# A change to a kernel

A Trainium2 kernel in raw Bass. Each change is traced through the code before it is run; then its result is given, and at the end why.

## The inputs

From the reference program:

~~~python
kernel_name = 'mk_sandwich_d2_jaxref_r8_5852d9'
~~~

The reference program's inputs, by name, type and shape:

~~~text
L0_attn_x: float32 [4, 512, 256]
L0_attn_Wq: float32 [256, 2048]
L0_attn_Wk: float32 [256, 2048]
L0_attn_Wv: float32 [256, 2048]
L0_attn_Wo: float32 [2048, 256]
L0_attn_betas: float32 [1, 16, 1, 128]
L0_ffn_router_w: float32 [8, 256]
L0_ffn_w_gate_up: float32 [8, 256, 1024]
L0_ffn_w_down: float32 [8, 512, 256]
L0_ffn_shared_gate_up: float32 [256, 1024]
L0_ffn_shared_down: float32 [512, 256]
L1_attn_Wq: float32 [256, 256]
L1_attn_Wk: float32 [256, 256]
L1_attn_Wv: float32 [256, 256]
L1_attn_Wo: float32 [256, 256]
L1_ffn_weight: float32 [256, 256]
L1_ffn_scale_weight: float32 [256]
L1_ffn_bias: float32 [256]
~~~

## The kernel

This version passes the check below. Parts that the changes do not touch are left out, as marked.

~~~python
from contextlib import ExitStack
import concourse.bass as bass
from concourse import mybir
P = 128
B, S, D = 4, 512, 256
H, DK, SEG = 16, 128, 64
NSEG = S // SEG
NJ = S // P
NT = B * NJ
DC = D // P
MEM = DK + 1
EPS = 1e-5
# ... lines 13 to 18 stand in the diff
MASKED = -1e30
ALU = mybir.AluOpType
ACT = mybir.ActivationFunctionType
AX = mybir.AxisListType
F32 = mybir.dt.float32
ds = bass.ds
# ... lines 25 to 29 left out
def plan_banks():
# ... lines 31 to 46 left out
    used, turn, bank = [0] * 4, {}, {}
    for n in range(-1, H + 1):
        for at, name in enumerate(full):
            kind = name[0]
# ... lines 51 to 61 left out
class Body:
# ... lines 63 to 65 left out
        self.par = first % 2
# ... lines 67 to 69 left out
    def count(self, per_body, c=0):
# ... lines 71 to 79 left out
def sandwich(nc, dram, out):
    with ExitStack() as ctx:
# ... lines 82 to 85 left out
        def sems(name, n):
            return [sem(f"{name}{i}") for i in range(n)]
# ... lines 88 to 90 left out
        ident = sb("ident", [P, P])
# ... lines 92 to 94 left out
        stats = sb("stats", [P, NT, 6])
# ... lines 96 to 98 left out
        minushalf = sb("minushalf", [P, NJ])
# ... lines 100 to 106 left out
        Y = sb("Y", [P, H, D])
# ... lines 108 to 139 left out
        x1 = carve(NT, D)
        wgu = carve(E + 1, DC, 2 * F)
        wdn = carve(E + 1, FC, D)
        shared = carve(NT, D)
# ... lines 144 to 148 left out
        yj = carve(2, D)
# ... lines 150 to 160 left out
        before = carve(NT, E)
# ... lines 162 to 175 left out
        lnst = carve(4, 6)
        lnm = carve(LNS * 4, 2)
        lnv = carve(LNS * 4)
        lnr = carve(LNS * 4)
# ... lines 180 to 187 left out
        x3 = carve(2, NJ, D)
        xn3 = carve(2, NJ, D)
# ... lines 190 to 194 left out
        lnout = carve(2, NJ, D)
# ... lines 196 to 198 left out
        x2_d = nc.dram_tensor("residual", [B * S, D], F32).ap()
# ... lines 200 to 226 left out
        mem_copied = sems("mem_copied", 2)
        read_done = sems("read_done", 2)
        rden_ready = sems("rden_ready", 2)
        fromm_ready = sems("fromm_ready", 2)
        delta_ready = sems("delta_ready", 2)
# ... lines 232 to 241 left out
        experts_loaded = sem("experts_loaded")
        post_consts = sem("post_consts")
        ln_step = sem("ln_step")
        ln_var = sem("ln_var")
        ln_rstd = sem("ln_rstd")
        x1_ready = sem("x1_ready")
# ... lines 248 to 250 left out
        xrow_ready = sem("xrow_ready")
        x_turned = sem("x_turned")
        xj_copied = sem("xj_copied")
        x_used = sem("x_used")
# ... lines 255 to 266 left out
        down_done = sem("down_done")
        y_out = sem("y_out")
        x2_stored = sem("x2_stored")
        xn2_ready = sem("xn2_ready")
        x2_turned = sem("x2_turned")
        x2T_copied = sem("x2T_copied")
        o_done = sem("o_done")
        o_used = sem("o_used")
        x3_ready = sem("x3_ready")
        xn3_ready = sem("xn3_ready")
        t3_done = sem("t3_done")
        x3T_copied = sem("x3T_copied")
        f_done = sem("f_done")
        f_used = sem("f_used")
        x4_ready = sem("x4_ready")
        kv_step = sem("kv_step")
# ... lines 283 to 289 stand in the diff
        vh_done = sems("vh_done", 2)
        x4_stored = sems("x4_stored", 2)
        by_head = "b (i h r) d -> h (b i) r d"
        x_h = dram["L0_attn_x"].rearrange(by_head, h=H, r=4)
        x2_h = x2_d.rearrange("(g h r) d -> h g r d", h=H, r=4)
# ... lines 295 to 301 stand in the diff
        def sigma_places(m, b, qk):
            pairs = sqk[:, m, b].rearrange("p s c -> p (s c)").rearrange("p (j x) -> p j x", j=NJ)
            if qk:
                return pairs[:, :, SEG:3 * SEG]
# ... lines 306 to 309 left out
        def bodies(eng, body):
            body(Body(-1))
            body(Body(0))
            with eng.Fori(0, (H - 2) // 2) as turn:
# ... lines 314 to 318 left out
        def _(sp):
            for b in range(B):
                sp.dma_start(xin[:, b], x_v[b]).then_inc(loaded_x[b], 16)
            sp.wait_ge(consts, 12)
            xs_t = xs_d.rearrange("(t p) d -> p t d", p=P)
            sp.dma_start(xs_t[:, 0:NT], Y[:]).then_inc(xs_zeroed, 16)
            sp.dma_start(xs_t[:, NT:JOBS], Y[:, 0:JOBS - NT]).then_inc(xs_zeroed, 16)
            sp.dma_start(braw, beta_v.partition_broadcast(P)).then_inc(loaded_beta, 16)
            def load_w(g, par):
                for c in range(3):
                    sp.dma_start(wqkv[:, par, c], w_v[c][:, :, ds(g * DK, DK)]).then_inc(w_loaded[par], 16)
            load_w(0, 0)
            load_w(1, 1)
            sp.dma_start(wo, wo_v).then_inc(wo_loaded, 16)
            def load_next(g, par):
                sp.wait_ge(proj_done, g - 1)
# ... lines 335 to 338 left out
            sp.wait_ge(attn_done, 1)
            for t in range(NT):
                sp.dma_start(x1[:, t], x_h[t]).then_inc(x1_loaded[t // 4], 16)
            sp.dma_start(rwraw[0:E, :], dram["L0_ffn_router_w"]).then_inc(small_loaded, 16)
            sp.dma_start(bias, dram["L1_ffn_bias"].partition_broadcast(P)).then_inc(small_loaded, 16)
            with nc.allow_non_contiguous_dma("256 numbers"):
                sp.dma_start(wscale, dram["L1_ffn_scale_weight"].rearrange("(c p) -> p c", p=P)).then_inc(small_loaded, 16)
            for w, name in enumerate(["L1_attn_Wq", "L1_attn_Wk", "L1_attn_Wv", "L1_attn_Wo", "L1_ffn_weight"]):
                sp.dma_start(l1raw[:, w], dram[name].rearrange("(c p) n -> p c n", p=P)).then_inc(l1_loaded, 16)
            sp.dma_start(wgu[:, E], dram["L0_ffn_shared_gate_up"].rearrange("(c p) n -> p c n", p=P)).then_inc(shared_loaded, 16)
            sp.dma_start(wdn[:, E], dram["L0_ffn_shared_down"].rearrange("(c p) n -> p c n", p=P)).then_inc(shared_loaded, 16)
            for e in range(E):
                sp.dma_start(wgu[:, e], dram["L0_ffn_w_gate_up"][e].rearrange("(c p) n -> p c n", p=P)).then_inc(experts_loaded, 16)
                sp.dma_start(wdn[:, e], dram["L0_ffn_w_down"][e].rearrange("(c p) n -> p c n", p=P)).then_inc(experts_loaded, 16)
            sp.wait_ge(xs_scattered, 16 * NT)
            def load_rows(j, par):
                sp.wait_ge(x_turned, j + ROUTED - 1)
                sp.dma_start(xrow[:, par], xs_d[ds(j * P, P), :]).then_inc(xs_loaded[par], 16)
            with sp.Fori(0, JOBS // 2) as pair:
# ... lines 358 to 366 stand in the diff
            out_v = out.rearrange("b (j p) d -> b p j d", p=P)
            for b in range(2):
                sp.dma_start(x2n[:, b], x2_v[b]).then_inc(x2n_loaded[b], 16)
            for b in range(B):
                sp.wait_ge(x4_ready, b + 1)
                sp.dma_start(out_v[b], x4[:, b % 2]).then_inc(x4_stored[b % 2], 16)
                if b + 2 < B:
                    sp.dma_start(x2n[:, b % 2], x2_v[b + 2]).then_inc(x2n_loaded[b % 2], 16)
            for par in range(2):
                sp.wait_ge(x4_stored[par], 16 * (B // 2))
        @block.gpsimd
        def _(pool):
            pool.memset(ident[:], 0.0).then_inc(consts, 1)
# ... lines 380 to 382 left out
            pool.memset(minushalf[:], -0.5).then_inc(consts, 1)
            pool.memset(delta[:], 1.0).then_inc(consts, 1)
            pool.memset(Y[:], 0.0).then_inc(consts, 1)
# ... lines 386 to 396 left out
            for b in range(B):
                pool.wait_ge(x_var, b + 1)
                pool.tensor_tensor(rstd[:, b * NJ:(b + 1) * NJ], vareps[:, b * NJ:(b + 1) * NJ], minushalf[:],
                                   ALU.pow).then_inc(x_rstd, 1)
            def body(n):
                if not n.heads_on:
                    return
                for b in range(B):
                    for qk in range(2):
                        t = 2 * b + qk
                        pool.wait_ge(raw_ready, n.count(2 * B, 2 * B + t + 1))
                        if n.first >= 0 or t >= 2:
                            pool.wait_ge(sigma_done, n.count(2 * B, 2 * B + t - 1))
                        pool.tensor_tensor(plus1[:, t % 2], raw[:, qk, b], seed_r[:, 0, DK:MEM].to_broadcast([P, S]),
                                           ALU.add).then_inc(plus1_done, 1)
# ... lines 412 to 418 left out
            pool.iota(jobi.bitcast(mybir.dt.int32), [[1, JOBS + 1]], base=0, channel_multiplier=0).then_inc(post_consts, 1)
            pool.wait_ge(post_consts, 5)
            pool.tensor_copy(down8, chosen[:, 0:E].bitcast(mybir.dt.int32)).then_inc(post_consts, 1)
            pool.tensor_copy(jobno, jobi.bitcast(mybir.dt.int32)).then_inc(post_consts, 1)
# ... lines 423 to 433 stand in the diff
                pool.wait_ge(xs_ready, t + 1)
# ... lines 435 to 441 stand in the diff
                store_y(pair * 2 + 1, 1)
            store_y(JOBS - 1, 0)
            pool.wait_ge(y_stored[0], 16 * ((JOBS + 1) // 2))
            pool.wait_ge(y_stored[1], 16 * (JOBS // 2))
# ... lines 446 to 453 stand in the diff
            for b in range(B):
                dve.wait_ge(loaded_x[b], 16)
                for j in range(NJ):
                    dve.bn_stats(stats[:, b * NJ + j], xin[:, b, j]).then_inc(x_stats, 1)
                for j in range(NJ):
                    t = b * NJ + j
                    dve.wait_ge(x_stats, NJ * 2 * b + j + 1)
                    dve.bn_aggr(mv[:, t], stats[:, t]).then_inc(x_stats, 1)
                dve.wait_ge(x_stats, NJ * 2 * (b + 1))
                dve.tensor_scalar(vareps[:, b * NJ:(b + 1) * NJ], mv[:, b * NJ:(b + 1) * NJ, 1], EPS, None,
                                  ALU.add).then_inc(x_var, 1)
            for b in range(B):
                dve.wait_ge(x_rstd, b + 1)
                for j in range(NJ):
                    t = b * NJ + j
                    dve.tensor_scalar(xnorm[:, b, j], xin[:, b, j], mv[:, t, 0:1], rstd[:, t:t + 1],
                                      ALU.subtract, ALU.mult).then_inc(x_normed, 1)
            dve.wait_ge(beta_e, 1)
            dve.tensor_scalar(b1, b1, 1.0, None, ALU.add).then_inc(beta_step, 1)
# ... lines 473 to 476 left out
            def combine(n, j, back):
# ... lines 478 to 480 left out
                for r in range(2):
                    dve.wait_ge(fromm_ready[r], n.count(NSEG, 2 * j + 2 - NSEG * back))
                dve.wait_ge(rinv_ready, n.count(B, B - B * back))
# ... lines 484 to 491 left out
            def deltas(n, i):
                o, k = own(i), own(i + 1)
                for r in range(2):
                    dve.wait_ge(read_done[r], n.count(NSEG, i + 1))
# ... lines 496 to 498 left out
                    dve.wait_ge(rden_ready[r], n.count(NSEG, i + 1))
# ... lines 500 to 505 left out
            def scores_shift(n, b):
# ... lines 507 to 509 left out
                dve.tensor_tensor(sm[:, b % 2], w, mask[:].unsqueeze(1).to_broadcast([P, NJ, SEG]),
                                  ALU.add).then_inc(freed[n.BANK[name]], 1)
                dve.wait_ge(freed[n.BANK[name]], n.turn(name) + 1)
                dve.tensor_reduce(rowmax[:, b % 2], sm[:, b % 2], AX.X, ALU.max).then_inc(max_ready, 1)
                dve.wait_ge(max_ready, n.count(B, B + b + 1))
                dve.tensor_tensor(sm[:, b % 2], sm[:, b % 2],
                                  rowmax[:, b % 2].unsqueeze(2).to_broadcast([P, NJ, SEG]),
                                  ALU.subtract).then_inc(score_shifted, 1)
            def row_sums(n, b):
                dve.wait_ge(probs_ready, n.count(B, B + b + 1))
                dve.tensor_reduce(rowsum[:, b], pbd[:, b], AX.X, ALU.add).then_inc(sum_ready, 1)
                dve.wait_ge(sum_ready, n.count(B, B + b + 1))
                dve.reciprocal(rinv[:, 1 - n.par, b], rowsum[:, b]).then_inc(rinv_ready, 1)
            def values(n, b):
# ... lines 524 to 527 left out
                dve.tensor_tensor(vb[:, 1 - n.par, b], w, bB[:, ds(g * P, P)].unsqueeze(1).to_broadcast([P, NJ, P]),
                                  ALU.mult).then_inc(vb_ready, 1)
                dve.wait_ge(vb_ready, n.count(B, B + b + 1))
                dve.tensor_tensor(v1[:, 1 - n.par, b], w, vb[:, 1 - n.par, b], ALU.subtract).then_inc(freed[n.BANK[name]], 1)
            def sigmas(n, b):
                for qk in range(2):
# ... lines 534 to 536 left out
                    dve.wait_ge(plus1_done, n.count(2 * B, 2 * B + t + 1))
# ... lines 538 to 542 left out
            def body(n):
                for i in range(NSEG):
                    if i % 2 == 0:
                        if i == 0 and n.tail:
                            combine(n, NJ - 1, 1)
                        elif i and n.chain:
# ... lines 549 to 558 left out
                        if n.heads_on and SUM_AT[b] == i:
                            row_sums(n, b)
                    for b in range(B):
                        if n.heads_on and QK_AT[b] == i:
# ... lines 563 to 605 stand in the diff
            dve.wait_ge(small_loaded, 48)
            for c in range(DC):
                dve.tensor_scalar(l1raw[:, 4, c], l1raw[:, 4, c], wscale[:, c:c + 1], None, ALU.mult).then_inc(wscaled, 1)
            def norm_row(u, t, par):
                if not (isinstance(u, int) and u < 2):
                    dve.wait_ge(x_turned, u - 1)
                dve.tensor_scalar(xrow[:, par], x1[:, ds(t, 1)].rearrange("p a d -> p (a d)"),
                                  lnm[:, ds(t + 4 * NJ, 1), 0], lnr[:, ds(t + 4 * NJ, 1)],
                                  ALU.subtract, ALU.mult).then_inc(xrow_ready, 1)
            def top(t, par):
                dve.wait_ge(x_used, t + 1)
                dve.tensor_copy(logit[:, ds(t, 1)].rearrange("p a e -> p (a e)"),
                                mflat[par][:, 0:E]).then_inc(logit_copied, 1)
            norm_row(0, 0, 0)
            for t in range(2):
                norm_row(t + 1, t + 1, (t + 1) % 2)
                top(t, t % 2)
            with dve.Fori(1, NT // 2 - 1) as pair:
# ... lines 624 to 662 left out
            chain(dve.tensor_tensor_scan(ends, ones[:, 0:E], tilesf, 0.0, ALU.mult, ALU.add))
            chain(dve.tensor_tensor(starts, ends, tilesf, ALU.subtract))
            chain(dve.tensor_scalar(starts, starts, float(P), None, ALU.mult))
            chain(dve.tensor_tensor(running, running, wide(starts, NT, 2), ALU.add))
            chain(dve.tensor_tensor(before, mflat[0][:, 0:NT * E].rearrange("p (t e) -> p t e", e=E),
                                    running.rearrange("p e t -> p t e"), ALU.add))
            chain(dve.tensor_tensor(before, before, onehot, ALU.mult))
            chain(dve.tensor_reduce(posf, before, AX.X, ALU.add))
            chain(dve.tensor_copy(posi, posf))
            for t in range(NT):
                dve.tensor_scalar(Y[:, t], x1[:, t], lnm[:, 4 * NJ + t, 0:1], gate[:, t:t + 1],
                                  ALU.subtract, ALU.mult).then_inc(xs_ready, 1)
            chain(dve.tensor_tensor(later, jobno.unsqueeze(2).to_broadcast([P, JOBS + 1, E]), wide(ends, JOBS + 1, 1),
                                    ALU.is_ge))
            chain(dve.tensor_reduce(jobe, later, AX.X, ALU.add))
            chain(dve.tensor_scalar(jobi.bitcast(mybir.dt.int32), jobe, float(E - 1), None, ALU.min))
            def hidden(n, par):
# ... lines 680 to 705 stand in the diff
                dve.wait_ge(qkv_done[e], 3 * b + 3)
                qb, kb, vbk = (work[0:3] if e == 0 else [work[3], flat[0], flat[1]])
                dve.tensor_tensor(kv[:, e], kbuf[:, e], vbk[:, 0:S], ALU.mult).then_inc(kv_step, 1)
                dve.wait_ge(kv_step, 2 * (2 * b + e) + 1)
                dve.tensor_tensor_scan(kvt[:, e], ones[:, 0:1].to_broadcast([P, S]), kv[:, e], 0.0,
                                       ALU.mult, ALU.add).then_inc(kv_step, 1)
                dve.wait_ge(kv_step, 2 * (2 * b + e) + 2)
                dve.scalar_tensor_tensor(out=vh[:, b % 2, e], in0=kvt[:, e], scalar=DENOM, in1=qb[:, 0:S],
                                         op0=ALU.mult, op1=ALU.mult).then_inc(vh_done[e], 1)
            running_sums(0, 0)
            running_sums(0, 1)
# ... lines 717 to 744 stand in the diff
                for jj in range(2):
                    dve.wait_ge(f_done, 2 * b + jj + 1)
# ... lines 747 to 754 stand in the diff
                dve.tensor_tensor(x4[:, m], lnout[:, m], x3[:, m], ALU.add).then_inc(x4_ready, 1)
        @block.scalar
        def _(act):
            act.wait_ge(loaded_beta, 16)
            act.activation(b1, braw, ACT.Exp, scale=-1.0).then_inc(beta_e, 1)
            for b in range(B):
                for c in range(DC):
                    g = b * DC + c
                    act.wait_ge(xT_written[g % 4], g // 4 + 1)
                    act.copy(xT[:, c, b], work[g % 4][:]).then_inc(xT_copied, 1)
            act.wait_ge(consts, 12)
            def copy_out(n, name, dst):
# ... lines 767 to 771 left out
                act.copy(dst, w).then_inc(freed[k], 1)
            def project_copies(n, b):
                for qk in range(2):
# ... lines 775 to 777 left out
                    act.copy(raw[:, qk, b], work[k][:]).then_inc(raw_ready, 1)
                    act.activation(sigma_places(1 - n.par, b, qk), like(work[k][:], qk), ACT.Exp)\
                        .then_inc(freed[k], 1)
            def from_memory(n, i):
                o = own(i)
                for r in range(2):
                    act.wait_ge(rden_ready[r], n.count(NSEG, i + 1))
# ... lines 785 to 789 left out
            def mem_copy(n, i):
                for r in range(2):
                    act.wait_ge(mem_written[r], n.count(NSEG, i + 2))
                    act.copy(mem[:, 2 * r:2 * r + 2, 0:MEM], memp[r][:, :, 0:MEM]).then_inc(mem_copied[r], 1)
            def body(n):
                m = 1 - n.par
                for i in range(NSEG):
# ... lines 797 to 820 left out
                    for b in range(B):
                        if n.heads_on and SC_AT[b] == i:
                            act.wait_ge(score_shifted, n.count(B, B + b + 1))
# ... lines 824 to 833 left out
            act.copy(rowmax[:, 0], rowmax[:, 1]).then_inc(attn_done, 1)
            act.wait_ge(attn_done, 1)
            for w in range(5):
                act.wait_ge(l1_turned, w + 1)
                to = wqkvT[:, w] if w < 3 else wofT[:, w - 3]
                act.copy(to.rearrange("p c d -> p (c d)"), work[w % 4][:]).then_inc(l1_copied, 1)
            act.wait_ge(l1_turned, 6)
            act.copy(rwT.rearrange("p c e -> p (c e)"), work[1][:, 0:DC * E]).then_inc(l1_copied, 1)
            def row_turned(u, par):
                act.wait_ge(x_turned, u + 1)
                if not (isinstance(u, int) and u < 2):
                    act.wait_ge(x_used, u - 1)
                act.copy(xj[:, par], flat[par][:, 0:D]).then_inc(xj_copied, 1)
            for u in range(2):
                row_turned(u, u % 2)
            with act.Fori(1, NT // 2) as pair:
                for par in range(2):
                    row_turned(pair * 2 + par, par)
            row_turned(SHARED, 0)
            act.wait_ge(top_done, 1)
            act.activation(gate, toplogit, ACT.Exp, scale=-1.0).then_inc(gate_exp, 1)
            def silu(n, par):
                act.wait_ge(x_used, n + NT + 1)
                act.activation(sgate[:, par], work[2 * par][:], ACT.Silu).then_inc(silu_done, 1)
# ... lines 858 to 891 stand in the diff
            with act.Fori(1, (JOBS - 1) // 2 - 1) as pair:
# ... lines 893 to 913 stand in the diff
            keys(0, 0)
            keys(0, 1)
            for b in range(B):
                if b + 1 < B:
                    keys(b + 1, 0)
                for jj in range(2):
                    act.wait_ge(t3_done, 2 * b + jj + 1)
                    act.copy(x3T[:, b % 2, 2 * jj:2 * jj + 2].rearrange("p j d -> p (j d)"),
                             mflat[jj][:, 0:2 * D]).then_inc(x3T_copied, 1)
# ... lines 923 to 925 left out
        def _(pe):
            pe.wait_ge(consts, 12)
            for b in range(B):
                pe.wait_ge(x_normed, NJ * (b + 1))
                for c in range(DC):
                    g = b * DC + c
# ... lines 932 to 936 left out
            pe.wait_ge(xT_copied, DC * B)
# ... lines 938 to 946 left out
            def project_qk(n, b):
                m = 1 - n.par
                for qk in range(2):
                    w, done = into(n, ("qk"[qk], b))
# ... lines 951 to 954 left out
                    ins.then_inc(done, 1)
# ... lines 956 to 958 left out
            def project_v(n, b):
                m = 1 - n.par
                w, done = into(n, ("V", b))
# ... lines 962 to 965 left out
                ins.then_inc(done, 1)
            def turn_keys(n, b):
                m = 1 - n.par
                pe.wait_ge(sigma_done, n.count(2 * B, 2 * B + 2 * b + 2))
                w, done = into(n, ("sk", b))
# ... lines 971 to 974 left out
            def scores(n, b):
                consumed(n, ("k", b))
                w, done = into(n, ("sc", b))
# ... lines 978 to 982 left out
            def turn_probs(n, b):
                pe.wait_ge(probs_ready, n.count(B, B + b + 1))
                w, done = into(n, ("PT", b))
# ... lines 986 to 990 left out
            def probs_values(n, j):
                w, done = into(n, ("PV", j))
# ... lines 993 to 995 left out
            def turn_att(n, j, back):
                pe.wait_ge(att_ready, n.count(NJ, j + 1 - NJ * back))
                consumed(n, ("PV", j), back)
                w, done = into(n, ("attT", j))
# ... lines 1000 to 1002 left out
            def project_out(n):
# ... lines 1004 to 1006 left out
                w, done = into(n, ("Wo",))
# ... lines 1008 to 1066 left out
            for w in range(5):
                if w == 4:
                    pe.wait_ge(wscaled, DC)
                    pe.wait_ge(l1_copied, 1)
                for c in range(DC):
                    for r in range(DC):
                        ins = pe.transpose(work[w % 4][:, c * D + r * P:c * D + (r + 1) * P],
                                           l1raw[:, w, r, c * P:(c + 1) * P], ident[:])
# ... lines 1075 to 1077 left out
            for c in range(DC):
                ins = pe.transpose(work[1][:, c * E:(c + 1) * E], rwraw[0:E, c * P:(c + 1) * P], ident[0:E, 0:E])
            ins.then_inc(l1_turned, 1)
            pe.wait_ge(l1_copied, 6)
            def turn_row(u, par):
                if not (isinstance(u, int) and u < 2):
                    pe.wait_ge(xj_copied, u - 1)
                for c in range(DC):
# ... lines 1086 to 1092 stand in the diff
                if not (isinstance(t, int) and t < 2):
                    pe.wait_ge(logit_copied, t - 1)
                for c in range(DC):
                    ins = pe.matmul(mflat[par][:, 0:E], xj[:, par, c * P:(c + 1) * P], rwT[:, c], start=(c == 0),
                                    stop=(c == DC - 1))
                ins.then_inc(x_used, 1)
            turn_norm(0, 0)
            for t in range(2):
                turn_norm(t + 1, (t + 1) % 2)
                logits(t, t % 2)
            with pe.Fori(1, NT // 2 - 1) as pair:
                for par in range(2):
                    turn_norm(pair * 2 + (par + 1), 1 - par)
                    logits(pair * 2 + par, par)
            for t in range(NT - 2, NT):
                turn_norm(t + 1, (t + 1) % 2)
                logits(t, t % 2)
            def gate_up(n, par, e):
                pe.wait_ge(xj_copied, n + NT + 1)
                if not (isinstance(n, int) and n < 2):
                    pe.wait_ge(h_ready, n - 1)
                for half in range(2):
                    for c in range(DC):
                        ins = pe.matmul(work[2 * par + half][:], xj[:, par, c * P:(c + 1) * P],
                                        wgu[:, e, c, half * F:(half + 1) * F] if isinstance(e, int) else
                                        wgu_flat[:, ds(e * (DC * 2 * F) + (c * 2 * F + half * F), F)],
                                        start=(c == 0), stop=(c == DC - 1))
                ins.then_inc(x_used, 1)
            def turn_hidden(n, par):
                pe.wait_ge(h_ready, n + 1)
                if not (isinstance(n, int) and n == 0):
                    pe.wait_ge(hT_copied, n)
                for k in range(FC):
                    ins = pe.transpose(mflat[0][:, k * P:(k + 1) * P], hrow[:, par, k * P:(k + 1) * P], ident[:])
                ins.then_inc(hT_turned, 1)
            def down(n, par, e):
                pe.wait_ge(hT_copied, n + 1)
                if not (isinstance(n, int) and n == 0):
                    pe.wait_ge(y_out, n)
                for k in range(FC):
                    ins = pe.matmul(mflat[1][:, 0:D], hcol[:, par, k * P:(k + 1) * P],
                                    wdn[:, e, k] if isinstance(e, int) else
                                    wdn_flat[:, ds(e * (FC * D) + k * D, D)],
                                    start=(k == 0), stop=(k == FC - 1))
                ins.then_inc(down_done, 1)
# ... lines 1138 to 1140 left out
            gate_up(0, 0, E)
            turn_norm(SHARED + 1, 1)
# ... lines 1143 to 1145 left out
            pe.matmul(mflat[0][:, 0:NT * E], tri, hot, start=True, stop=True).then_inc(ranks_done, 1)
            pe.matmul(mflat[1][:, 0:NT * E], ones, hot, start=True, stop=True).then_inc(ranks_done, 1)
            pe.wait_ge(xs_ready, 1)
            def shared_tile(n, par):
                turn_hidden(n - 1, par)
                gate_up(n, 1 - par, E)
                down(n - 1, par, E)
# ... lines 1153 to 1201 stand in the diff
                    pe.wait_ge(vh_done[e], b)
                for w in (1, 2, 0):
                    for c in range(DC):
# ... lines 1205 to 1211 stand in the diff
            for b in range(B):
                m = b % 2
                for e in range(2):
                    pe.wait_ge(vh_done[e], b + 1)
                for jj in range(2):
                    if b:
                        pe.wait_ge(f_used, 2 * b)
                    for x in range(2):
                        for e in range(2):
                            j = 2 * jj + x
                            ins = pe.matmul(mflat[jj][:, x * D:(x + 1) * D], vh[:, m, e, j * P:(j + 1) * P], wofT[:, 0, e],
# ... lines 1223 to 1226 left out
                for jj in range(2):
                    pe.wait_ge(xn3_ready, NJ * b + 2 * jj + 2)
                    pe.wait_ge(o_used, NJ * b + 2 * jj + 2)
# ... lines 1230 to 1262 left out
~~~

## The check

Each version is built for the chip and then run in the instruction-level simulator with its race detector on. The run must end, and the outputs must be finite and agree with the reference within bounds. A version can fail by a data race, a semaphore race, a deadlock, NaN or inf, wrong values, a read of memory that it has not written, or a refusal by the build. The simulator fills memory that was never written with NaN and refuses most reads of bytes that still belong to an earlier tile.

## Change 1, to the kernel above

~~~diff
--- before.py
+++ after.py
@@ -13,6 +13,9 @@
 E, F = 8, 512
 FC = F // P
 JOBS = NT + E - 1
+EARLY = NT // 2
+LATE = EARLY + JOBS
+NJOBS = NT + JOBS
 LNS = 4 * NJ + 3 * B
 DENOM = float(D) ** 0.5 / S
 SCALE = float(DK) ** -0.5
@@ -283,7 +286,7 @@
         x1_loaded = sems("x1_loaded", NJ)
         xs_loaded = sems("xs_loaded", 2)
         y_stored = sems("y_stored", 2)
-        y_gathered = sems("y_gathered", NJ)
+        y_gathered = sems("y_gathered", NT // 2)
         x2n_loaded = sems("x2n_loaded", 2)
         k_copied = sems("k_copied", 2)
         qkv_done = sems("qkv_done", 2)
@@ -295,7 +298,16 @@
         flat = [readp[r][:].rearrange("p a c -> p (a c)") for r in range(2)]
         mflat = [memp[r][:].rearrange("p a c -> p (a c)") for r in range(2)]
         posi = pos.bitcast(mybir.dt.uint32)
-        SHARED, ROUTED = NT, 2 * NT
+        SHARED, ROUTED = NT, NT + EARLY
+        X2_LAG = 4
+        def late_groups():
+            for i in range(NT // 2 + 1):
+                if i:
+                    yield "x2", i - 1
+                if i < NT // 2:
+                    yield "moe", i
+        def slot(kind, p):
+            return {"moe": 2 * NT, "x2": 3 * NT}[kind] + 2 * p
         block = ctx.enter_context(nc.Block())
         def own(i):
             return slice(SEG * (i % 2), SEG * (i % 2) + SEG)
@@ -358,9 +370,9 @@
                 load_rows(pair * 2, 0)
                 load_rows(pair * 2 + 1, 1)
             load_rows(JOBS - 1, 0)
-            for g in range(NJ):
-                sp.wait_ge(x1_ready, NJ + g + 1)
-                for t in range(4 * g, 4 * g + 4):
+            for p in range(NT // 2):
+                sp.wait_ge(x1_ready, NJ + p + 1)
+                for t in (2 * p, 2 * p + 1):
                     sp.dma_start(x2_h[t], x1[:, t]).then_inc(x2_stored, 16)
             sp.wait_ge(x2_stored, 16 * NT)
             x2_v = x2_d.rearrange("(b j p) d -> b p j d", j=NJ, p=P)
@@ -423,11 +435,12 @@
             pool.memset(resets[:, :, 0], 0.0).then_inc(post_consts, 1)
             pool.affine_select(out=tri, in_=tri, compare_op=ALU.is_ge, fill=0.0, base=-1,
                                pattern=[[1, P]], channel_multiplier=-1).then_inc(post_consts, 1)
-            def rstds(k):
-                pool.wait_ge(ln_var, k + 1)
-                pool.tensor_tensor(lnr[:, 4 * k:4 * k + 4], lnv[:, 4 * k:4 * k + 4], minushalf[:],
-                                   ALU.pow).then_inc(ln_rstd, 1)
-            for k in range(2 * NJ):
+            groups = [0]
+            def rstds(k, n=4):
+                groups[0] += 1
+                pool.wait_ge(ln_var, groups[0])
+                pool.tensor_tensor(lnr[:, k:k + n], lnv[:, k:k + n], minushalf[:, 0:n], ALU.pow).then_inc(ln_rstd, 1)
+            for k in range(0, 2 * NT, 4):
                 rstds(k)
             pool.wait_ge(xs_zeroed, 32)
             for t in range(NT):
@@ -435,7 +448,7 @@
                 pool.indirect_dma_start(out=xs_d, out_offset=bass.IndirectOffsetOnAxis(posi[:, t:t + 1], 0),
                                         in_=Y[:, t], in_offset=None).then_inc(xs_scattered, 16)
             def store_y(j, par):
-                pool.wait_ge(y_out, j + NT + 1)
+                pool.wait_ge(y_out, j + EARLY + 1)
                 pool.dma_start(ys_d[ds(j * P, P), :], yj[:, par]).then_inc(y_stored[par], 16)
             with pool.Fori(0, JOBS // 2) as pair:
                 store_y(pair * 2, 0)
@@ -446,8 +459,10 @@
             for t in range(NT):
                 pool.indirect_dma_start(out=Y[:, t], out_offset=None, in_=ys_d,
                                         in_offset=bass.IndirectOffsetOnAxis(posi[:, t:t + 1], 0))\
-                    .then_inc(y_gathered[t // 4], 16)
-            for k in range(2 * NJ, LNS):
+                    .then_inc(y_gathered[t // 2], 16)
+            for kind, p in late_groups():
+                rstds(slot(kind, p), 2)
+            for k in range(4 * NT, 4 * LNS, 4):
                 rstds(k)
         @block.vector
         def _(dve):
@@ -563,43 +578,43 @@
                             sigmas(n, b)
             bodies(dve, body)
             dve.wait_ge(attn_done, 1)
-            done = [0, 0]
+            done = [0, 0, 0]
             def step(ins):
                 done[0] += 1
                 ins.then_inc(ln_step, 1)
-            def ln_stats(tiles):
-                k = done[1]
-                for x in range(4):
+            def ln_stats(tiles, k=None, n=4):
+                if k is None:
+                    k = done[2]
+                    done[2] += n
+                for x in range(n):
                     step(dve.bn_stats(lnst[:, x], tiles[:, x]))
-                for x in range(4):
-                    dve.wait_ge(ln_step, done[0] - 3)
-                    step(dve.bn_aggr(lnm[:, 4 * k + x], lnst[:, x]))
+                for x in range(n):
+                    dve.wait_ge(ln_step, done[0] - n + 1)
+                    step(dve.bn_aggr(lnm[:, k + x], lnst[:, x]))
                 dve.wait_ge(ln_step, done[0])
-                dve.tensor_scalar(lnv[:, 4 * k:4 * k + 4], lnm[:, 4 * k:4 * k + 4, 1], EPS, None,
-                                  ALU.add).then_inc(ln_var, 1)
+                dve.tensor_scalar(lnv[:, k:k + n], lnm[:, k:k + n, 1], EPS, None, ALU.add).then_inc(ln_var, 1)
                 done[1] += 1
-            def ln_apply(to, tiles, k, signal=None):
-                dve.wait_ge(ln_rstd, k + 1)
-                for x in range(4):
-                    ins = dve.tensor_scalar(to[:, x], tiles[:, x], lnm[:, 4 * k + x, 0:1],
-                                            lnr[:, 4 * k + x:4 * k + x + 1], ALU.subtract, ALU.mult)
+                return k, done[1]
+            def ln_apply(to, tiles, stats, signal=None, n=4):
+                k, count = stats
+                dve.wait_ge(ln_rstd, count)
+                for x in range(n):
+                    ins = dve.tensor_scalar(to[:, x], tiles[:, x], lnm[:, k + x, 0:1],
+                                            lnr[:, k + x:k + x + 1], ALU.subtract, ALU.mult)
                     if signal is not None:
                         ins.then_inc(signal, 1)
-                    elif x == 3:
+                    elif x == n - 1:
                         step(ins)
             def group(a, g):
                 return a[:, 4 * g:4 * g + 4]
-            def residual(g, k):
-                ln_apply(group(Y, g), group(Y, g), k)
+            of_y = [ln_stats(group(Y, g)) for g in range(NJ)]
+            for g in range(NJ):
+                dve.wait_ge(x1_loaded[g], 64)
+                ln_apply(group(Y, g), group(Y, g), of_y[g])
                 dve.wait_ge(ln_step, done[0])
                 dve.tensor_tensor(group(x1, g), group(x1, g), group(Y, g), ALU.add).then_inc(x1_ready, 1)
-                dve.wait_ge(x1_ready, k % NJ + 1 + (NJ if k >= 2 * NJ else 0))
+                dve.wait_ge(x1_ready, g + 1)
                 ln_stats(group(x1, g))
-            for g in range(NJ):
-                ln_stats(group(Y, g))
-            for g in range(NJ):
-                dve.wait_ge(x1_loaded[g], 64)
-                residual(g, g)
             dve.wait_ge(ln_rstd, 2 * NJ)
             dve.wait_ge(post_consts, 9)
             dve.wait_ge(l1_loaded, 16 * 5)
@@ -680,26 +695,48 @@
                 dve.wait_ge(silu_done, n + 1)
                 dve.tensor_tensor(hrow[:, par], sgate[:, par], work[2 * par + 1][:], ALU.mult).then_inc(h_ready, 1)
             hidden(0, 0)
-            with dve.Fori(0, (NT - 2) // 2) as pair:
+            with dve.Fori(0, (EARLY - 2) // 2) as pair:
                 for par in range(2):
                     n = pair * 2 + (par + 1)
                     norm_row(n + (SHARED + 1), n + 1, par)
                     hidden(n, 1 - par)
-            hidden(NT - 1, 1)
+            hidden(EARLY - 1, 1)
             with dve.Fori(0, JOBS // 2) as pair:
                 for par in range(2):
-                    hidden(pair * 2 + (NT + par), par)
-            hidden(NT + JOBS - 1, 0)
-            dve.wait_ge(y_out, NT)
-            for g in range(NJ):
-                dve.wait_ge(y_gathered[g], 64)
-                step(dve.tensor_tensor(group(Y, g), group(Y, g), group(shared, g), ALU.add))
+                    hidden(pair * 2 + (EARLY + par), par)
+            norm_row(SHARED + LATE, EARLY, LATE % 2)
+            hidden(LATE - 1, 0)
+            def two(a, p):
+                return a[:, 2 * p:2 * p + 2]
+            stats_of = {}
+            def moe_sum(p):
+                dve.wait_ge(y_gathered[p], 32)
+                dve.wait_ge(y_out, 2 * p + 2 if 2 * p < EARLY else 2 * p + 2 + JOBS)
+                step(dve.tensor_tensor(two(Y, p), two(Y, p), two(shared, p), ALU.add))
                 dve.wait_ge(ln_step, done[0])
-                ln_stats(group(Y, g))
-            for g in range(NJ):
-                residual(g, 2 * NJ + g)
-            for g in range(NJ):
-                ln_apply(group(Y, g), group(x1, g), 3 * NJ + g, xn2_ready)
+                stats_of["moe", p] = ln_stats(two(Y, p), slot("moe", p), 2)
+            def make_x2(p):
+                ln_apply(two(Y, p), two(Y, p), stats_of["moe", p], n=2)
+                dve.wait_ge(ln_step, done[0])
+                dve.tensor_tensor(two(x1, p), two(x1, p), two(Y, p), ALU.add).then_inc(x1_ready, 1)
+                dve.wait_ge(x1_ready, NJ + p + 1)
+                stats_of["x2", p] = ln_stats(two(x1, p), slot("x2", p), 2)
+            def norm_x2(p):
+                ln_apply(two(Y, p), two(x1, p), stats_of["x2", p], xn2_ready, 2)
+            def x2_work(i):
+                for lag, what in ((2, norm_x2), (1, make_x2), (0, moe_sum)):
+                    if 0 <= i - lag < NT // 2:
+                        what(i - lag)
+            for t in range(EARLY, NT):
+                n = t + JOBS
+                if t + 1 < NT:
+                    norm_row(SHARED + n + 1, t + 1, (n + 1) % 2)
+                hidden(n, n % 2)
+                if t > EARLY:
+                    x2_work(t - EARLY - 1)
+            for i in range(NT - EARLY - 1, NT // 2 + 2):
+                x2_work(i)
+            done[2] = 4 * NT
             def running_sums(b, e):
                 c = 3 * (2 * b + e)
                 dve.wait_ge(k_copied[e], b + 1)
@@ -717,28 +754,27 @@
             for b in range(B):
                 m = b % 2
                 pair = lambda jj: mflat[jj][:, 0:2 * D].rearrange("p (x d) -> p x d", x=2)
-                k = done[1]
+                k = done[2]
                 for x in range(NJ):
                     if x % 2 == 0:
                         dve.wait_ge(o_done, 2 * b + x // 2 + 1)
                     step(dve.bn_stats(lnst[:, x], pair(x // 2)[:, x % 2]))
                 for x in range(NJ):
                     dve.wait_ge(ln_step, done[0] - 3)
-                    step(dve.bn_aggr(lnm[:, 4 * k + x], lnst[:, x]))
+                    step(dve.bn_aggr(lnm[:, k + x], lnst[:, x]))
                 dve.wait_ge(ln_step, done[0])
-                dve.tensor_scalar(lnv[:, 4 * k:4 * k + 4], lnm[:, 4 * k:4 * k + 4, 1], EPS, None,
-                                  ALU.add).then_inc(ln_var, 1)
+                dve.tensor_scalar(lnv[:, k:k + 4], lnm[:, k:k + 4, 1], EPS, None, ALU.add).then_inc(ln_var, 1)
                 done[1] += 1
-                dve.wait_ge(ln_rstd, k + 1)
+                done[2] += 4
+                dve.wait_ge(ln_rstd, done[1])
                 for x in range(NJ):
-                    dve.tensor_scalar(lnout[:, m, x], pair(x // 2)[:, x % 2], lnm[:, 4 * k + x, 0:1],
-                                      lnr[:, 4 * k + x:4 * k + x + 1], ALU.subtract, ALU.mult).then_inc(o_used, 1)
+                    dve.tensor_scalar(lnout[:, m, x], pair(x // 2)[:, x % 2], lnm[:, k + x, 0:1],
+                                      lnr[:, k + x:k + x + 1], ALU.subtract, ALU.mult).then_inc(o_used, 1)
                 dve.wait_ge(o_used, NJ * (b + 1))
                 dve.wait_ge(x2n_loaded[m], 16 * (b // 2 + 1))
                 dve.tensor_tensor(x3[:, m], lnout[:, m], x2n[:, m], ALU.add).then_inc(x3_ready, 1)
                 dve.wait_ge(x3_ready, b + 1)
-                ln_stats(x3[:, m])
-                ln_apply(xn3[:, m], x3[:, m], k + 1, xn3_ready)
+                ln_apply(xn3[:, m], x3[:, m], ln_stats(x3[:, m]), xn3_ready)
                 if b + 1 < B:
                     running_sums(b + 1, 0)
                     running_sums(b + 1, 1)
@@ -747,8 +783,7 @@
                     dve.tensor_tensor(lnout[:, m, 2 * jj:2 * jj + 2], pair(jj), bias.unsqueeze(1).to_broadcast([P, 2, D]),
                                       ALU.add).then_inc(f_used, 1)
                 dve.wait_ge(f_used, 2 * b + 2)
-                ln_stats(lnout[:, m])
-                ln_apply(lnout[:, m], lnout[:, m], k + 2)
+                ln_apply(lnout[:, m], lnout[:, m], ln_stats(lnout[:, m]))
                 dve.wait_ge(ln_step, done[0])
                 if b >= 2:
                     dve.wait_ge(x4_stored[m], 16 * (b // 2))
@@ -858,34 +893,33 @@
             def turned_hidden(n, par):
                 act.wait_ge(hT_turned, n + 1)
                 act.copy(hcol[:, par], mflat[0][:, 0:F]).then_inc(hT_copied, 1)
-            def give_shared(n):
+            def give_shared(n, t):
                 act.wait_ge(down_done, n + 1)
-                act.copy(shared[:, ds(n, 1)].rearrange("p a d -> p (a d)"), mflat[1][:, 0:D]).then_inc(y_out, 1)
+                act.copy(shared[:, ds(t, 1)].rearrange("p a d -> p (a d)"), mflat[1][:, 0:D]).then_inc(y_out, 1)
             row_turned(SHARED + 1, 1)
             silu(0, 0)
-            with act.Fori(0, (NT - 2) // 2) as pair:
+            with act.Fori(0, (EARLY - 2) // 2) as pair:
                 for par in range(2):
                     n = pair * 2 + (par + 1)
                     turned_hidden(n - 1, par)
                     silu(n, 1 - par)
-                    give_shared(n - 1)
+                    give_shared(n - 1, n - 1)
                     row_turned(n + (SHARED + 1), par)
-            turned_hidden(NT - 2, 0)
-            silu(NT - 1, 1)
-            give_shared(NT - 2)
-            turned_hidden(NT - 1, 1)
-            give_shared(NT - 1)
-            row_turned(ROUTED, 0)
-            row_turned(ROUTED + 1, 1)
-            silu(NT, 0)
+            for n in (EARLY - 1, EARLY):
+                turned_hidden(n - 1, (n - 1) % 2)
+                silu(n, n % 2)
+                give_shared(n - 1, n - 1)
+                row_turned(n + SHARED + 1, (n + 1) % 2)
+            def give_routed(j, par, stored):
+                act.wait_ge(down_done, j + (EARLY + 1))
+                if stored is not None:
+                    act.wait_ge(y_stored[par], stored)
+                act.copy(yj[:, par], mflat[1][:, 0:D]).then_inc(y_out, 1)
             def routed_tile(pair, par):
-                n = pair * 2 + (NT + par + 1)
+                n = pair * 2 + (EARLY + par + 1)
                 turned_hidden(n - 1, par)
                 silu(n, 1 - par)
-                act.wait_ge(down_done, n)
-                if not isinstance(pair, int):
-                    act.wait_ge(y_stored[par], pair * 16)
-                act.copy(yj[:, par], mflat[1][:, 0:D]).then_inc(y_out, 1)
+                give_routed(pair * 2 + par, par, None if isinstance(pair, int) else pair * 16)
                 row_turned(n + (SHARED + 1), par)
             for par in range(2):
                 routed_tile(0, par)
@@ -893,21 +927,30 @@
                 for par in range(2):
                     routed_tile(pair, par)
             for j in range(JOBS - 2, JOBS + 1):
-                n = NT + j
-                par = (j - 1) % 2
-                turned_hidden(n - 1, par)
-                if j < JOBS:
-                    silu(n, 1 - par)
-                act.wait_ge(down_done, n)
-                act.wait_ge(y_stored[par], 16 * ((j - 1) // 2))
-                act.copy(yj[:, par], mflat[1][:, 0:D]).then_inc(y_out, 1)
-                if j + 1 < JOBS:
-                    row_turned(n + SHARED + 1, par)
+                n = EARLY + j
+                turned_hidden(n - 1, (n - 1) % 2)
+                silu(n, n % 2)
+                give_routed(j - 1, (j - 1) % 2, 16 * ((j - 1) // 2))
+                row_turned(n + SHARED + 1, (n + 1) % 2)
             x2T_v = x2T.rearrange("p c (g t r) -> p t c g r", t=NT, r=4)
-            for t in range(NT):
-                act.wait_ge(x2_turned, t + 1)
-                act.copy(x2T_v[:, t], flat[t % 2][:, 0:D].rearrange("p (c g r) -> p c g r", c=DC, r=4))\
-                    .then_inc(x2T_copied, 1)
+            def copy_x2T(p):
+                act.wait_ge(x2_turned, p + 1)
+                for x in range(2):
+                    ins = act.copy(x2T_v[:, 2 * p + x], flat[(p + X2_LAG + LATE) % 2][:, x * D:(x + 1) * D]
+                                   .rearrange("p (c g r) -> p c g r", c=DC, r=4))
+                ins.then_inc(x2T_copied, 1)
+            for t in range(EARLY + 1, NT + 1):
+                n = t + JOBS
+                turned_hidden(n - 1, (n - 1) % 2)
+                if t < NT:
+                    silu(n, n % 2)
+                if t - EARLY >= X2_LAG:
+                    copy_x2T(t - EARLY - X2_LAG)
+                give_shared(n - 1, t - 1)
+                if t + 1 < NT:
+                    row_turned(n + SHARED + 1, (n + 1) % 2)
+            for p in range(NT - EARLY - X2_LAG + 1, NT // 2):
+                copy_x2T(p)
             def keys(b, e):
                 act.wait_ge(qkv_done[e], 3 * b + 1)
                 act.copy(kbuf[:, e], (work[1] if e == 0 else flat[0])[:, 0:S]).then_inc(k_copied[e], 1)
@@ -1086,7 +1129,7 @@
                     ins = pe.transpose(flat[par][:, c * P:(c + 1) * P], xrow[:, par, c * P:(c + 1) * P], ident[:])
                 ins.then_inc(x_turned, 1)
             def turn_norm(u, par):
-                pe.wait_ge(xrow_ready, u + 1)
+                pe.wait_ge(xrow_ready, u + 1 - JOBS if isinstance(u, int) and u >= SHARED + LATE else u + 1)
                 turn_row(u, par)
             def logits(t, par):
                 pe.wait_ge(xj_copied, t + 1)
@@ -1153,49 +1196,63 @@
                 turn_norm(n + (SHARED + 1), par)
             for par in range(2):
                 shared_tile(par + 1, par)
-            with pe.Fori(1, (NT - 2) // 2) as pair:
+            with pe.Fori(1, (EARLY - 2) // 2) as pair:
                 for par in range(2):
                     shared_tile(pair * 2 + (par + 1), par)
-            turn_hidden(NT - 2, 0)
-            gate_up(NT - 1, 1, E)
-            down(NT - 2, 0, E)
-            turn_hidden(NT - 1, 1)
-            down(NT - 1, 1, E)
-            pe.wait_ge(experts_loaded, 32 * E)
             jobi_i = jobi.bitcast(mybir.dt.int32)
             def expert(j):
                 return pe.value_load(jobi_i[0:1, ds(j, 1)], min_val=0, max_val=E - 1)
-            def turn_sorted(j, par):
-                pe.wait_ge(xs_loaded[par], loads(j))
+            def turn_sorted(j, par, loads):
+                pe.wait_ge(xs_loaded[par], loads)
                 turn_row(j + ROUTED, par)
-            loads = lambda j: 16 * (j // 2 + 1)
-            turn_sorted(0, 0)
-            turn_sorted(1, 1)
-            gate_up(NT, 0, expert(0))
+            turn_hidden(EARLY - 2, 0)
+            gate_up(EARLY - 1, 1, E)
+            down(EARLY - 2, 0, E)
+            turn_sorted(0, 0, 16)
+            pe.wait_ge(experts_loaded, 32 * E)
+            turn_hidden(EARLY - 1, 1)
+            gate_up(EARLY, 0, expert(0))
+            down(EARLY - 1, 1, E)
+            turn_sorted(1, 1, 16)
             with pe.Fori(0, (JOBS - 1) // 2 - 1) as pair:
                 for par in range(2):
                     j = pair * 2 + (par + 1)
-                    turn_hidden(j + (NT - 1), par)
-                    gate_up(j + NT, 1 - par, expert(j))
-                    down(j + (NT - 1), par, expert(j - 1))
-                    pe.wait_ge(xs_loaded[par], pair * 16 + 32)
-                    turn_row(j + (ROUTED + 1), par)
+                    turn_hidden(j + (EARLY - 1), par)
+                    gate_up(j + EARLY, 1 - par, expert(j))
+                    down(j + (EARLY - 1), par, expert(j - 1))
+                    turn_sorted(j + 1, par, pair * 16 + 32)
             for j in range(JOBS - 2, JOBS + 1):
-                par = (j - 1) % 2
-                turn_hidden(j + NT - 1, par)
-                if j < JOBS:
-                    gate_up(j + NT, 1 - par, expert(j))
-                down(j + NT - 1, par, expert(j - 1))
+                n = EARLY + j
+                turn_hidden(n - 1, (n - 1) % 2)
+                gate_up(n, n % 2, expert(j) if j < JOBS else E)
+                down(n - 1, (n - 1) % 2, expert(j - 1))
                 if j + 1 < JOBS:
-                    turn_sorted(j + 1, par)
-            pe.wait_ge(xj_copied, 2 * NT + JOBS)
-            for t in range(NT):
-                pe.wait_ge(xn2_ready, t + 1)
-                if t >= 2:
-                    pe.wait_ge(x2T_copied, t - 1)
-                for c in range(DC):
-                    ins = pe.transpose(flat[t % 2][:, c * P:(c + 1) * P], Y[:, t, c * P:(c + 1) * P], ident[:])
+                    turn_sorted(j + 1, (j + 1) % 2, 16 * ((j + 1) // 2 + 1))
+                else:
+                    turn_norm(n + SHARED + 1, (n + 1) % 2)
+            def turn_x2(p):
+                pe.wait_ge(xn2_ready, 2 * p + 2)
+                if p >= 2:
+                    pe.wait_ge(x2T_copied, p - 1)
+                for x in range(2):
+                    for c in range(DC):
+                        ins = pe.transpose(flat[(p + X2_LAG + LATE) % 2][:, (x * DC + c) * P:(x * DC + c + 1) * P],
+                                           Y[:, 2 * p + x, c * P:(c + 1) * P], ident[:])
                 ins.then_inc(x2_turned, 1)
+            for t in range(EARLY + 1, NT + 1):
+                n = t + JOBS
+                turn_hidden(n - 1, (n - 1) % 2)
+                if t < NT:
+                    gate_up(n, n % 2, E)
+                if t - EARLY >= X2_LAG:
+                    turn_x2(t - EARLY - X2_LAG)
+                down(n - 1, (n - 1) % 2, E)
+                if t + 1 < NT:
+                    if t - EARLY > X2_LAG:
+                        pe.wait_ge(x2T_copied, t - EARLY - X2_LAG)
+                    turn_norm(n + SHARED + 1, (n + 1) % 2)
+            for p in range(NT - EARLY - X2_LAG + 1, NT // 2):
+                turn_x2(p)
             def project(b, e):
                 banks = [work[0], work[1], work[2]] if e == 0 else [work[3], flat[0], flat[1]]
                 if b:
@@ -1205,7 +1262,7 @@
                         ins = pe.matmul(banks[w][:, 0:S], wqkvT[:, w, c, e * P:(e + 1) * P],
                                         x2T[:, c, b * S:(b + 1) * S], start=(c == 0), stop=(c == DC - 1))
                     ins.then_inc(qkv_done[e], 1)
-            pe.wait_ge(x2T_copied, NT)
+            pe.wait_ge(x2T_copied, NT // 2)
             project(0, 0)
             project(0, 1)
             pe.wait_ge(y_out, NT + JOBS)
~~~

### Trace

1. Hunks in order.
- Constants: EARLY=8, LATE=31, NJOBS=39. `y_gathered` goes from 4 to 8 semaphores. ROUTED becomes 24 and X2_LAG 4; `late_groups` and `slot` are new.
- SP stores x2 by pairs of tiles.
- Pool: `rstds` counts groups and takes slots; `store_y` uses EARLY; gathers signal per pair.
- DVE: `ln_stats`/`ln_apply` take slots and sizes. The shared tiles split into 8 early and 8 late, and x2 work (Y, x1) runs between late tiles.
- DVE tail: `done[2]` gives slots.
- ACT: the split order, `give_routed`, `copy_x2T` on flat banks.
- PE: the `turn_norm` offset, the new job order, and `turn_x2` with 512 columns in a flat bank.

2. Layer-norm slots. `lnm` holds LNS*4 = 112 entries.
- `of_y` takes 0..15 and the x1 groups 16..31, which is what `norm_row` reads at `t + 4 * NJ`.
- `slot` gives moe 32..47 and x2 48..63.
- `done[2] = 4 * NT` = 64, then 12 groups of 4 end at 112, with no overrun.
- Pool: 8 groups, 16 late groups, then `range(64, 112, 4)` = 12.

3. Is Pool's group order DVE's? `late_groups` yields moe0; x2 0, moe1; ...; x2 7. DVE `x2_work(0)` does moe0. `x2_work(1)` does make_x2(0), then moe_sum(1). `x2_work(8)` does make_x2(7). The loop covers i=0..6 (t=9..15), and `range(7, 10)` covers the rest. Both sequences agree, so each `ln_var` count names the right slot. `minushalf[:, 0:n]` is legal for n=2.

4. `ln_stats` with n=2: after two bn_stats, the wait is `done[0] - n + 1` = base+1, then base+2 after the first aggr. Each is the matching bn_stats. `wait_ge(ln_step, done[0])` then covers lnst reuse.

5. Row numbering u.
- Router rows are 0..15, early shared 16..23, routed 24..46, late 47..54.
- `norm_row` on DVE produces 24 rows, then `norm_row(47, 8, 1)` makes `xrow_ready` 25. PE waits `47 + 1 - 23` = 25. For u=54 it is 32, and 24+8 = 32.
- xrow parity: u=47 writes xrow[1] after `x_turned >= 46`, so u=45 is turned. u=48 waits for 47, so SP's last load (u=46, par 0) is consumed.
- SP `load_rows(0)` waits 23, hence u=22 is turned.

6. PE early to routed. `shared_tile` covers n=1..6 and turns 18..23. Then come turn_hidden(6), gate_up(7), down(6), row 24. `gate_up(8)` waits `xj_copied >= 25`. ACT reaches row_turned(24) after silu(7) and give_shared(6), both already fed. The order turn_hidden(7), gate_up(8), down(7), row 25 matches ACT's n=8 trip.

7. Routed trips. The PE loop has 10 pairs, j=1..20. At pair 0, par 0, row j=2 waits 32 on `xs_loaded[0]`, which is its second load. The last, j=22, waits 192, which is 12 loads. ACT gives j=0..19 in routed tiles and 20..22 after. `give_routed(22, 0, 176)` needs stores 0,2..20, eleven of them. Job j is n=8+j, so `down_done >= j + 9` fits. `store_y` waits `j + 9` on `y_out`, again n+1.

8. Transition. PE j=23: turn_hidden(30), gate_up(31, 1, E), down(30), row 48. gate_up(31) needs `xj_copied >= 48`, given by ACT's row_turned(47) one trip before. DVE issues norm_row(47) before hidden(30), and norm_row(48) needs only u=46 turned. No circular wait appears.

9. Which flat bank does x2 take? At trip t, p=t-12 and the bank is `(p+35)%2` = (t+1)%2.
- That bank last held row u=t+39. `gate_up(n)` in the same trip waits `xj_copied >= t+40`, so ACT has read it. At t=16 there is no gate_up, but t=15 waited for 55, all rows.
- The next row u=t+40 goes to flat[t%2], held by x2(p-1). `wait_ge(x2T_copied, t - EARLY - X2_LAG)` = p covers it when t>12; at t=12 no x2 preceded.
- x2(p) over x2(p-2) waits `p - 1`. Columns reach 512 fp32, one bank, within the Trainium skill's PSUM rule of one bank per output. PE's writes and ACT's reads of one bank are always ordered.

10. Is there a deadlock among DVE, PE and ACT late?
- PE turn_x2(p) at t=p+12 needs norm_x2(p), which DVE does at t=p+11 after hidden.
- moe_sum(4) at t=13 needs `y_out >= 33`: tile 9, given by ACT at t=10. moe_sum(5) needs 35, from t=12. moe_sum(6) at DVE t=15 needs 37, from ACT t=14.
- ACT t=14 holds copy_x2T(2), whose norm is first in DVE's x2_work(4) at t=13. That chain goes forward.
- moe_sum(7) needs 39: give_shared(38) follows copy_x2T(4), which needs x2_work(6), already free to run.
- moe_sum(0) waits on gathers, which need `y_out` 31, reached before ACT's late loop. Nothing in that chain needs DVE after hidden(30). The loop is free.

11. x1 in place. make_x2(p) overwrites tiles 2p, 2p+1 at DVE t=p+10 (p<=5), while norm_row has read up to tile p+11. Since 2p+1 <= p+11 for p<=7, no later norm_row reads a changed tile. The shared values for tiles below 8 come with `y_out >= 2p+2`, the later ones with `+ JOBS`. `give_shared(n - 1, t - 1)` stores at tile t-1, so 31 maps to tile 8.

12. Y. Gathers fill it after all stores. `y_gathered[p] >= 32` is the full total of both DMAs, so the Trainium skill's warning on partial DMA counts does not bite. norm_x2 writes Y after `x1_ready` proves the add has read it. PE waits `2 * p + 2`.

13. x2T layout: transposes put tile x, chunk c at `(x * DC + c) * P`, and the copy reads `x * D` as (c g r), which matches. The first copy carries no increment, but ScalarE is strict FIFO and the second one signals. The readers wait `NT // 2` = 8.

14. Storage of x2T stands in omitted lines. It is now written from t=12 on, while xj, hrow, hcol and the E weights live. The printed lines cannot show an overlay. x2n, kv, kbuf and later buffers still start after `y_out` 39 or after ACT's last give, so their timing is not earlier in kind.

15. Tail. project(0,0) writes work[0..2]. turn_hidden(38) waited `h_ready >= 39`, so silu and hidden are finished there. project(0,1) uses flat after all x2T copies. mflat waits `y_out` 39. `ln_rstd` waits on `done[1]`, consistent with Pool's count.

16. Weighing: every counter and bank closes. The riskiest new access is turn_x2's write to a flat bank shared with row transposes, closed by gate_up's `xj_copied` wait and the `x2T_copied` wait before turn_norm. The residual doubt is the unseen placement of x2T. The forecast is that the version passes.

Verdict before the run: it passes the check (chance of passing: 84 in 100).

### Result

The version passed the check.

## Why change 1 passed

A near version failed with a data race:

~~~text
PsumBankConflict: PSUM bank conflict (core 0): Activation READ(readp0) and the earlier PE WRITE(readp0) both use PSUM bank 4, partitions 0-31, and nothing orders them: the earlier instruction is PE instruction #4172 and engine Activation is only synchronized with PE instructions through #4170.
Prior Instruction I-5999 :  PE Matmult out=[dt.float32@readp0_set+384:[[512, 128], [1, 128]]] in=[dt.float32@ident_set:[[128, 128], [1, 128]], dt.float32@Y_set+128:[[4096, 128], [1, 128]]] start_tensor_calc=True stop_tensor_calc=True is_transpose=True tile_size=(128, 128) tile_position=(0, 0)  update:S[x2_turned]++1
[cut]
~~~

From that version to this one (the hunks that bear on the fault; one other is left out):

~~~diff
--- before.py
+++ after.py
@@ -935,8 +935,9 @@
             x2T_v = x2T.rearrange("p c (g t r) -> p t c g r", t=NT, r=4)
             def copy_x2T(p):
-                for t in (2 * p, 2 * p + 1):
-                    act.wait_ge(x2_turned, t + 1)
-                    act.copy(x2T_v[:, t], flat[t % 2][:, D:2 * D].rearrange("p (c g r) -> p c g r", c=DC, r=4))\
-                        .then_inc(x2T_copied, 1)
+                act.wait_ge(x2_turned, p + 1)
+                for x in range(2):
+                    ins = act.copy(x2T_v[:, 2 * p + x], flat[(p + X2_LAG + LATE) % 2][:, x * D:(x + 1) * D]
+                                   .rearrange("p (c g r) -> p c g r", c=DC, r=4))
+                ins.then_inc(x2T_copied, 1)
             for t in range(EARLY + 1, NT + 1):
                 n = t + JOBS
@@ -944,9 +945,9 @@
                 if t < NT:
                     silu(n, n % 2)
+                if t - EARLY >= X2_LAG:
+                    copy_x2T(t - EARLY - X2_LAG)
                 give_shared(n - 1, t - 1)
                 if t + 1 < NT:
                     row_turned(n + SHARED + 1, (n + 1) % 2)
-                if t - EARLY >= X2_LAG:
-                    copy_x2T(t - EARLY - X2_LAG)
             for p in range(NT - EARLY - X2_LAG + 1, NT // 2):
                 copy_x2T(p)
@@ -1231,12 +1232,12 @@
                     turn_norm(n + SHARED + 1, (n + 1) % 2)
             def turn_x2(p):
-                for t in (2 * p, 2 * p + 1):
-                    pe.wait_ge(xn2_ready, t + 1)
-                    if t >= 2:
-                        pe.wait_ge(x2T_copied, t - 1)
+                pe.wait_ge(xn2_ready, 2 * p + 2)
+                if p >= 2:
+                    pe.wait_ge(x2T_copied, p - 1)
+                for x in range(2):
                     for c in range(DC):
-                        ins = pe.transpose(flat[t % 2][:, (DC + c) * P:(DC + c + 1) * P], Y[:, t, c * P:(c + 1) * P],
-                                           ident[:])
-                    ins.then_inc(x2_turned, 1)
+                        ins = pe.transpose(flat[(p + X2_LAG + LATE) % 2][:, (x * DC + c) * P:(x * DC + c + 1) * P],
+                                           Y[:, 2 * p + x, c * P:(c + 1) * P], ident[:])
+                ins.then_inc(x2_turned, 1)
             for t in range(EARLY + 1, NT + 1):
                 n = t + JOBS
@@ -1244,9 +1245,11 @@
                 if t < NT:
                     gate_up(n, n % 2, E)
+                if t - EARLY >= X2_LAG:
+                    turn_x2(t - EARLY - X2_LAG)
                 down(n - 1, (n - 1) % 2, E)
                 if t + 1 < NT:
+                    if t - EARLY > X2_LAG:
+                        pe.wait_ge(x2T_copied, t - EARLY - X2_LAG)
                     turn_norm(n + SHARED + 1, (n + 1) % 2)
-                if t - EARLY >= X2_LAG:
-                    turn_x2(t - EARLY - X2_LAG)
             for p in range(NT - EARLY - X2_LAG + 1, NT // 2):
                 turn_x2(p)
~~~

The easiest place to break is the sharing of the two `flat` banks between row transposes and x2 transposes. In trip t=12, n=35, so row 52 goes to `flat[0]`, while `flat[(p + X2_LAG + LATE) % 2]` with p=0 is `flat[1]`. That bank last held row 51, and `gate_up(35)` waits for `xj_copied` 52 before `turn_x2(0)`. From t=13 the wait on `x2T_copied` keeps the next row off an x2 tile still being read.

The near version called `turn_x2` after `turn_norm` and put x2 tile 0 in columns 256 to 511 of `flat[0]`, the other half of row 52's bank. The message's write, `readp0_set+384` from `Y_set+128`, is tile 0's second chunk, #4172. Scalar was synchronised through #4170, likely row 52's last transpose, so its read is likely `row_turned(52, 0)`. Nothing made PE wait for that copy. Disjoint columns do not help: the PSUM page states that two engines in one bank and quadrant at once collide. The bank choice and the order of the calls prevent this.

The x2T placement is not printed; the simulator pass shows no fault there, and the chip was not run.

The trace in hindsight. The forecast was right. Step 9 decided it: `(p+35)%2`, `xj_copied >= t+40` and the `x2T_copied` wait of p all recount correctly, and together they exclude the near version's conflict. Step 10's waits recount too: `y_out` 33, 35, 37 and 39 come from trips 10, 12, 14 and 16. Step 14 rested on left-out lines about where x2T lies; the pass settles that doubt for the simulator. Step 13 rests on the FIFO order of Scalar for its single increment.

To carry over. When a change interleaves a second stream of transposes into PSUM banks already in use, work out the bank of each stream per trip and find the wait that shows the other engine has finished reading that whole bank, not just the columns.
